# A change to a kernel

A Trainium2 kernel in raw Bass. Each change is traced through the code before it is run; then its result is given, and at the end why.

## The inputs

The reference program's inputs, by name, type and shape:

~~~text
L0_attn_x: float32 [4, 1024, 128]
L0_attn_W_in: float32 [128, 512]
L0_attn_conv_w: float32 [256, 4]
L0_attn_conv_b: float32 [256]
L0_attn_W_xproj: float32 [256, 40]
L0_attn_W_dt: float32 [8, 256]
L0_attn_b_dt: float32 [256]
L0_attn_A_log: float32 [256, 16]
L0_attn_D: float32 [256]
L0_attn_W_out: float32 [256, 128]
L0_ffn_wg: float32 [128, 8]
L0_ffn_w1: float32 [8, 128, 512]
L0_ffn_b1: float32 [8, 512]
L0_ffn_w2: float32 [8, 512, 128]
L0_ffn_b2: float32 [8, 128]
L1_attn_Wq: float32 [128, 128]
L1_attn_Wk: float32 [128, 128]
L1_attn_Wv: float32 [128, 128]
L1_attn_Wo: float32 [128, 128]
L1_attn_Wf1: float32 [128, 8]
L1_attn_Wf2: float32 [8, 128]
L1_attn_Wg1: float32 [128, 8]
L1_attn_Wg2: float32 [8, 128]
L1_attn_norm_weight: float32 [128]
L1_ffn_phi_w: float32 [2048, 128]
L1_ffn_phi_b: float32 [2048]
L1_ffn_expert_w: float32 [64, 128, 128]
L1_ffn_expert_b: float32 [64, 128]
~~~

## The kernel

This version passes the check below. Parts that the changes do not touch are left out, as marked.

~~~python
from contextlib import ExitStack
import numpy as np
import concourse.bass as bass
from concourse import mybir
F32 = mybir.dt.float32
BF16 = mybir.dt.bfloat16
U32 = mybir.dt.uint32
ALU = mybir.AluOpType
ACT = mybir.ActivationFunctionType
AX = mybir.AxisListType.X
P = 128
CHUNK = 512
EPS = 1e-5
LOWEST = -3.0e38
BATCH, TIME, D = 4, 1024, 128
TOKENS = BATCH * TIME
TILES = TOKENS // P
PER_BATCH = TIME // P
# ... lines 19 to 21 left out
E, K, H = 8, 2, 512
# ... lines 23 to 33 left out
NEXP, PSLOT = 64, 32
SOFT = NEXP * PSLOT
ST = SOFT // P
EPT = P // PSLOT
NH = NEXP // 2
UNITS = 2 * TILES
RING = 4
HW = SOFT // 2
# ... lines 42 to 50 left out
SP = 4
# ... lines 52 to 62 left out
def build(nc, a, out, disp, ytok, bvals, vrows, lrows):
    with ExitStack() as ctx:
        def sb(name, shape, dt=F32):
            return ctx.enter_context(nc.sbuf_tensor(name, shape, dt))
        sems = {}
        def sem(name):
            if name not in sems:
                sems[name] = ctx.enter_context(nc.semaphore(name))
            return sems[name]
# ... lines 72 to 77 left out
        X = sb("X", [P, TILES, D])
# ... lines 79 to 81 left out
        loads = [[], []]
        def resident(name, shape, src, dt=F32):
            t = sb("c_" + name, shape, dt)
            full = t[tuple(slice(None) for _ in shape)]
            loads[name not in ("ident", "rev", "wg", "row_id")].append((full, src))
            return t
        ident = resident("ident", [P, P], a["k_ident"])
# ... lines 89 to 92 left out
        b2 = resident("b2", [P, E, D], a["L0_ffn_b2"].partition_broadcast(P))
# ... lines 94 to 101 left out
        phiT = sb("c_phiT", [P, SOFT])
# ... lines 103 to 108 left out
        Wfg1 = resident("Wfg1", [P, P], a["h_Wfg1"])
        Wfg2 = resident("Wfg2", [P, 2, D], a["h_Wfg2"])
        norm_w = resident("norm_w", [P, 1], a["h_norm_w"])
# ... lines 112 to 117 stand in the diff
        eps = sb("eps", [P, 1])
        zero = sb("zero", [P, ROW])
        diag_D = sb("diag_D", [P, DT, P])
        W_bc3 = sb("W_bc3", [P, DT, LOW])
        one_row = sb("one_row", [P, LOW], BF16)
        A_neg = sb("A_neg", [P, DT, DS])
        stats = sb("stats", [P, TILES, 6])
        ln_s = sb("ln_s", [P, 9, TILES])
        stage = sb("stage", [P, HALVES, CHUNK])
        ARENA = 120 * 256
        arena = sb("arena", [P, ARENA])
        class Cut:
            def __init__(self):
                self.at = 0
            def __call__(self, shape, dt=F32):
                n = int(np.prod(shape))
# ... lines 134 to 146 left out
        cut = Cut()
        cut.at = ARENA - 6 * P
        setup_at = cut.at
        tri_f = cut([P])
# ... lines 151 to 156 stand in the diff
        dtile = cut([EC, PER_CHUNK, ROW])
        dT = stage
        hT = cut([EC, HB, CHUNK])
# ... lines 160 to 175 left out
        cut = Cut()
# ... lines 177 to 182 left out
        BCs = cut([TOKENS], BF16)
# ... lines 184 to 188 left out
        cut.at = 0
# ... lines 190 to 196 left out
        cut = Cut()
# ... lines 198 to 202 left out
        cut.at = NEXP * D + ST * D
# ... lines 204 to 216 left out
        vb.append(cut([TIME]))
# ... lines 218 to 220 left out
        cut = Cut()
        We = cut([NEXP, D])
        Lc = cut([RING, HW])
        mxC = [cut([TILES, PSLOT])]
        eb_at = cut.at
        eb = cut([ST, D])
        Ed = cut([RING, HW])
        Dd = cut([RING, HW])
# ... lines 229 to 233 left out
        mxC.append(cut([TILES, PSLOT]))
        cut.at = NEXP * D
        Yt = cut([ST, D])
        Lt = [cut([SOFT])]
        cut.at = eb_at
        Ec_last = cut([ST, P])
        Ec = [cut([ST, P]) for _ in range(RING - 1)] + [Ec_last]
        slotX = cut([SOFT])
# ... lines 242 to 247 stand in the diff
        part = [b2[:, j, :] for j in range(2)]
        lnz = b2[:, 2, :]
        Rz = [b2[:, 3 + j, :] for j in range(3)]
        def pbank(i, n=1):
            return ps[:, i, :] if n == 1 else ps[:, i:i + n, :].rearrange("p a b -> p (a b)")
# ... lines 253 to 259 left out
        def over(t, n):
            return t.unsqueeze(2).to_broadcast([t.shape[0], t.shape[1], n])
# ... lines 262 to 273 left out
        def stored_rows(s, u):
            return 16 * (2 + (UNITS // RING + 1) * s + u // RING + 1)
        def value_rows_stored(g):
            return 16 * (3 + (UNITS // RING if g < RING else 0))
        def loaded_rows(s, t):
            return 16 * (1 + SCANS // NB + (TILES + HD * BATCH) // NB * s + t // NB + 1)
# ... lines 280 to 312 left out
        def _(sp_):
            def tokens_in(b):
                sp_.dma_start(X[:, PER_BATCH * b:PER_BATCH * (b + 1), :],
                              a["L0_attn_x"][b].rearrange("(j p) d -> p j d", p=P)).then_inc(sem(f"row_in{b}"), 16)
            def clear_wide(t, name):
                n = 8 * t.shape[1]
                sp_.dma_start(t.rearrange("(p a c) d -> p a (c d)", p=P, c=8),
                              blank[:, 0:n].unsqueeze(1).to_broadcast([P, SLOTS // P // 8, n])).then_inc(sem(name), 16)
# ... lines 321 to 328 left out
            def clear(t, name):
                width = t.shape[1]
                sp_.dma_start(t.rearrange("(p a) d -> p a d", p=P),
                              zero[:, 0:width].unsqueeze(1).to_broadcast([P, SLOTS // P, width])).then_inc(sem(name), 16)
            for dst, src in loads[1]:
                sp_.dma_start(dst, src).then_inc(sem("consts1"), 16)
            def experts(m, k):
# ... lines 336 to 349 left out
                def rows(chunk, c, turned):
# ... lines 351 to 372 left out
                for g in range(TILES // GROUP):
                    sp_.dma_start(yg[:, GROUP * g:GROUP * (g + 1), :, :], yv[:, GROUP * g:GROUP * (g + 1), :, :])\
                        .then_inc(sem(f"got{g}"), 16)
# ... lines 376 to 386 left out
            for g in range(SCANS):
# ... lines 388 to 390 left out
                sp_.dma_start(Bs[:, g % NB, :], bvals[n, TIME * b:TIME * (b + 1)].partition_broadcast(P)).then_inc(sem(f"row_in{g % NB}"), 16)
            sp_.wait_ge(sem("scan_sum"), SCANS)
            sp_.dma_start(phiT[:, :], a["h_phi_wT"]).then_inc(sem("consts1"), 16)
            stage_end(sp_, 2)
            sp_.wait_ge(sem("phi_ps"), 4)
# ... lines 396 to 411 stand in the diff
                    if t >= len(Lt):
                        sp_.wait_ge(sem("LT"), 2 * (TILES * s + t - len(Lt) + 1))
                    elif q in (1, 2):
                        sp_.wait_ge(sem("xns"), TILES * s + TILES // 2 * q)
                    elif q == 3:
                        sp_.wait_ge(sem("Ed"), UNITS * (s + 1))
                        sp_.wait_ge(sem("Es"), UNITS * (s + 1))
                        sp_.wait_ge(sem("mD"), UNITS * (s + 1))
# ... lines 420 to 425 stand in the diff
                    half = slice(CHUNK * h, CHUNK * (h + 1))
                    sp_.wait_ge(sem("v_s"), 2 * b + h + 1)
                    sp_.dma_start(vrows[b][:, half], v_s[:, b % 2, half]).then_inc(sem(f"got{2 * b + h}"), 16)
                for h in range(HALVES):
                    sp_.wait_ge(sem(f"got{2 * b + h}"), value_rows_stored(2 * b + h))
                rows_by_v = vrows[b].rearrange("(h v) t -> v h t", v=HD)
                for v in range(HD):
# ... lines 433 to 435 left out
                    sp_.dma_start(vb[n % NB], rows_by_v[v].unsqueeze(1).to_broadcast([HEADS, HD, TIME]))\
                        .then_inc(sem(f"row_in{n % NB}"), 16)
# ... lines 438 to 453 left out
        def _(pool):
# ... lines 455 to 493 left out
            def step_size(v):
                b, h = v // 2, v % 2
                pool.wait_ge(sem("sp3"), v + 1)
                for d in range(DT):
                    part = slice(CHUNK * d, CHUNK * (d + 1))
                    pool.tensor_tensor(dlt[d][:, b * TIME + CHUNK * h:b * TIME + CHUNK * (h + 1)], sp_relu[:, v % SP, part],
                                       sp_ln[:, v % SP, part], ALU.add).then_inc(sem("delta"), 1)
            def input_term(g):
                b, d, n = unit(g)
                hold(pool, sem("dtu"), g // DS + 1)
                hold(pool, sem(f"row_in{g % NB}"), 16 * (g // NB + 2))
                if g >= NW:
                    hold(pool, sem("scan_sum"), g + 1 - NW)
                pool.tensor_tensor(w[g % NW], dtu[:, g // DS % 2, :], Bs[:, g % NB, :], ALU.mult).then_inc(sem("scan_in"), 1)
            def output_term(g):
                hold(pool, sem("scan"), g + 1)
                hold(pool, sem("Cs"), g // 2 + 1)
                pool.tensor_tensor(w[g % NW], w[g % NW], Cs[:, g // 2 % 2, :], ALU.mult).then_inc(sem("term_pool"), 1)
# ... lines 512 to 526 left out
            def soft(s, k, beside=None):
                base = UNITS * s
                def normalise(u, r):
                    hold(pool, sem("rD"), u + 1)
                    if not below(u, RING):
                        hold(pool, sem("slotX"), u + 1 - RING)
                    pool.tensor_tensor(Dd[:, r, :].rearrange("p (n q) -> p n q", q=PSLOT),
                                       Ed[:, r, :].rearrange("p (n q) -> p n q", q=PSLOT),
                                       over(rD[:, r, :], PSLOT), ALU.mult).then_inc(sem("Dd"), 1)
                def shift(u, r):
# ... lines 537 to 539 left out
                    pool.tensor_tensor(Ed[:, r, PSLOT * NA:].rearrange("p (n q) -> p n q", q=PSLOT),
                                       Lc[:, r, PSLOT * NA:].rearrange("p (n q) -> p n q", q=PSLOT),
                                       over(mD[:, r, NA:], PSLOT), ALU.add).then_inc(sem("Es"), 1)
# ... lines 543 to 546 left out
                        if beside and r == 1 and below(i, 1):
                            beside()
                        if not below(RING * i + r, 2):
                            normalise(u - 2, (r - 2) % RING)
# ... lines 551 to 562 stand in the diff
                pool.wait_ge(sem(f"row_in{n % NB}"), 16 * (SCANS // NB + 2 + (TILES + n) // NB))
                if v == 0:
                    pool.wait_ge(sem("kq"), 4 * b + 2)
                if n == IN_COMBINE:
# ... lines 567 to 569 left out
                pool.tensor_tensor(kv[n % NKV], k_s[:, b % 2, :], vb[n % NB], ALU.mult).then_inc(sem("scan_in"), 1)
            def query_term(n):
# ... lines 572 to 574 left out
                pool.tensor_tensor(kv[n % NKV], kv[n % NKV], q_s[:, n // HD % 2, :], ALU.mult).then_inc(sem("term_pool"), 1)
            def heads(y):
                for h in range(HALVES):
# ... lines 578 to 580 left out
                    pool.tensor_tensor(nrm[:, h, :], og[:, y % 2, CHUNK * h:CHUNK * (h + 1)], rms[:, h, :], ALU.mult)\
# ... lines 582 to 598 left out
        def _(act):
            chain = Chain(act, "act_chain")
# ... lines 601 to 617 left out
            def ln_copies(n, b, h, bank):
                c = 2 * b + h
                if n in KEPT:
                    hold(act, sem("ln_x"), 8 * n + c + 1)
                    act.activation(XN[:, ds(4 * c, 4), 0:D], stage[:, h, :].rearrange("p (j d) -> p j d", d=D),
                                   ACT.Copy).then_inc(sem("ln_keep"), 1)
                hold(act, sem("ln_T"), 8 * n + c + 1)
                rows = P - 1 if n == 3 else P
                act.activation(XT[0:rows, ds(b, 1), CONV_PAD + CHUNK * h:CONV_PAD + CHUNK * (h + 1)].rearrange("p a t -> p (a t)"),
                               pbank(bank)[0:rows, :], ACT.Copy).then_inc(sem("ln_XT"), 1)
# ... lines 628 to 640 left out
            def first_taps(v, h):
                for d in range(DT):
# ... lines 643 to 645 left out
                    act.activation(cacc[:, d, :], tap(d, h, 0), ACT.Copy, scale=conv_w[:, d, 0:1]).then_inc(sem(f"tap{d}"), 1)
            def experts(m, k):
# ... lines 648 to 654 left out
                if m == 0:
                    act.wait_ge(sem("consts1"), 16 * len(loads[1]))
# ... lines 657 to 663 left out
                def evac_T(v, c):
                    hold(act, sem("d_T"), v + 1)
                    act.activation(dT[:, c, :], pbank(c), ACT.Copy).then_inc(sem("dT"), 1)
# ... lines 667 to 716 left out
            def low_rank(v, b, h):
                hold(act, sem("bc_ps"), v + 1)
                act.activation(BCs[0:96, ds(b * TIME + CHUNK * h, CHUNK)], pbank(6 + h)[0:96, :], ACT.Copy).then_inc(sem("dts"), 1)
                if below(v, 1):
                    act.wait_ge(sem("ones"), 8)
                act.activation(dts[0:LOW - 96, ds(b, 1), CHUNK * h:CHUNK * (h + 1)].rearrange("p a t -> p (a t)"),
                               pbank(6 + h)[96:LOW, :], ACT.Copy).then_inc(sem("dts"), 1)
# ... lines 724 to 739 left out
            def output_gate(g):
# ... lines 741 to 745 left out
                act.activation(Cs[:, g // 2 % 2, :], pbank(0, 2), ACT.Copy).then_inc(sem("Cs"), 1)
# ... lines 747 to 763 left out
            def soft(s, k, beside=None, ahead=None):
                base = UNITS * s
                def copy_xt(t, r):
                    if not below(t, 2):
                        hold(act, sem("L"), base + 2 * t - 2)
                    act.activation(xts[:, r, :], XT[:, ds(t // PER_BATCH, 1), ds(CONV_PAD + (P * t) % TIME, P)]
                                   .rearrange("p a t -> p (a t)"), ACT.Copy).then_inc(sem("xts"), 1)
                def copy_xn(t, r):
                    if not below(t, 2):
                        hold(act, sem("slotX"), base + 2 * t - 2)
                    act.activation(xns[:, r, :], XN[:, ds(t, 1), 0:D].rearrange("p a d -> p (a d)"),
                                   ACT.Copy).then_inc(sem("xns"), 1)
                def copy_L(u, r):
                    hold(act, sem("L"), base + u + 1)
                    if not below(u, RING):
                        hold(act, sem("Es"), base + u + 1 - RING)
                        hold(act, sem("mD"), base + u + 1 - RING)
                        hold(act, sem(f"got{r}"), stored_rows(s, 0) - 16 + 16 // RING * (u - r))
                    act.activation(Lc[:, r, :], pbank(2 * (r % 2), 2), ACT.Copy).then_inc(sem("Lc"), 1)
                def units(i):
                    last = isinstance(i, int) and i == UNITS // RING - 1
                    for r in range(RING):
# ... lines 786 to 802 left out
                        act.activation(Ed[:, r, PSLOT * NA:], Ed[:, r, PSLOT * NA:], ACT.Exp).then_inc(sem("Ed"), 1)
# ... lines 804 to 818 left out
                def slots_root(h):
                    act.wait_ge(sem("slot_v"), 2 * s + h + 1)
                    chain(act.activation(slotB[:, 1024 * h:1024 * (h + 1)], pbank(4 + 2 * h, 2), ACT.Ln, bias=eps[:, :]))
# ... lines 822 to 830 left out
                def exp_T(t, p):
# ... lines 832 to 834 left out
                        act.wait_ge(sem("Yt"), 4 * (s + 1))
                    if p == 0 and t >= RING:
                        act.wait_ge(sem("Y"), v + 1 - RING)
                    act.activation(Ec[t % RING][:, 8 * p:8 * (p + 1), :].rearrange("p a b -> p (a b)"), pbank(2 * p, 2), ACT.Exp)\
                        .then_inc(sem("Ec"), 1)
                def inverse_sum(t):
                    v = first + t
                    act.wait_ge(sem("total"), v + 1)
                    act.activation(lnz, pbank(4)[:, 0:P], ACT.Ln).then_inc(sem("lnz"), 1)
                    act.wait_ge(sem("lnz"), v + 1)
# ... lines 845 to 850 stand in the diff
                exp_T(0, 1)
                slots_root(0)
                slots_root(1)
# ... lines 854 to 873 left out
                act.activation(Wo[:, :], Wo[:, :], ACT.Copy, scale=norm_w[:, 0:1]).then_inc(sem("Wo_w"), 1)
# ... lines 875 to 885 left out
            def value_rows(x):
                if x >= 2:
                    act.preload_act_table(ACT.Sigmoid)
                for h in range(HALVES):
                    act.wait_ge(sem("v_ps"), 2 * x + h + 1)
                    if x >= 2:
                        act.wait_ge(sem(f"got{2 * (x - 2) + h}"), value_rows_stored(2 * (x - 2) + h))
                    act.activation(v_s[:, x % 2, CHUNK * h:CHUNK * (h + 1)], gla_bank(x, "v", h), ACT.Copy).then_inc(sem("v_s"), 1)
            def low_rows(x):
                for h in range(HALVES):
                    act.wait_ge(sem("low_ps"), 2 * x + h + 1)
                    act.activation(low[:, h, :], gla_bank(x, "low", h), ACT.Copy).then_inc(sem("low"), 1)
# ... lines 898 to 918 left out
            def forget_bank(b):
# ... lines 920 to 924 left out
                act.activation(pbank(0, 2), f_s, ACT.Copy).then_inc(sem("f_bank"), 1)
            def query_bank(b):
# ... lines 927 to 929 left out
                act.activation(pbank(2, 2), q_s[:, b % 2, :], ACT.Copy).then_inc(sem("q_bank"), 1)
# ... lines 931 to 1017 left out
        def _(dve):
            chain = Chain(dve, "dve_chain")
# ... lines 1020 to 1031 left out
            def ln_shift(n, c):
                dve.wait_ge(sem("ln_rstd"), 8 * n + c + 1)
                dve.scalar_tensor_tensor(ln_s[:, 0, 4 * c:4 * (c + 1)], ln_s[:, 4, 4 * c:4 * (c + 1)], -1.0,
                                         ln_s[:, 7, 4 * c:4 * (c + 1)], ALU.mult, ALU.mult).then_inc(sem("ln_shift"), 1)
# ... lines 1036 to 1069 left out
            def locate(m, r, q=0):
# ... lines 1071 to 1091 left out
                dve.tensor_tensor(put_at[:, TILES * q + PER_CHUNK * c0:TILES * q + PER_CHUNK * c1], slot[:, q, ts], far[:, q, ts],
                                  ALU.add).then_inc(sem("slots"), 1)
# ... lines 1094 to 1101 left out
            for c in range(CHUNKS):
                if c % 2 == 0:
                    dve.wait_ge(sem(f"row_in{c // 2}"), 16)
                ln_statistics(0, c)
                if c == 1:
                    dve.wait_ge(sem("consts0"), 16 * len(loads[0]))
                    chain(dve.tensor_scalar(tri[:, :], tri_f, -1.0, None, ALU.add))
# ... lines 1109 to 1118 left out
            def derive():
                dve.wait_ge(sem("consts1"), 16 * len(loads[1]))
                for d in range(DT):
                    dve.tensor_scalar(diag_D[:, d, :], ident[:, :], D_skip[:, d:d + 1], None, ALU.mult)
                dve.tensor_copy(W_bc3[:, :, 96:96 + RANK], W_x[:, :, 0:RANK])
                dve.memset(W_bc3[:, :, 96 + RANK:97 + RANK], 0.0)
                dve.tensor_copy(W_bc3[:, :, 97 + RANK:LOW], W_x[:, :, RANK:RANK + DS])
                chain(dve.memset(one_row[:, :], 0.0))
# ... lines 1127 to 1132 stand in the diff
                d21, e2, den, gt1, gt2 = g1[4], g1[5], g1[6], g1[7], g1[8]
                ok = g64[1].rearrange("p (a b) -> p a b", b=TILES)
                dve.tensor_tensor(d21, g1[1], g1[0], ALU.subtract).then_inc(sem("gates"), 1)
                chain(dve.tensor_scalar(ok, place, CAP + 0.5, None, ALU.is_lt))
                dve.wait_ge(sem("g_exp"), m + 1)
                chain(dve.tensor_scalar(den, e2, 1.0, None, ALU.add))
                chain(dve.reciprocal(gt1, den))
                chain(dve.tensor_tensor(gt2, e2, gt1, ALU.mult))
                for q, g in enumerate((gt1, gt2)):
                    chain(dve.scalar_tensor_tensor(gate[:, q, :], g, 0.5, ok[:, q, :], ALU.mult, ALU.mult))
# ... lines 1143 to 1145 left out
                for g in range(TILES // PUT):
                    dve.wait_ge(sem(f"put{g}"), 16 * PUT * (K * m + 1))
                    ids = XN[:, PUT * g:PUT * (g + 1), D]
                    dve.tensor_scalar(ids, ids, 1.0, None, ALU.add).then_inc(sem("second"), 1)
                sbase = 16 * m
                def places(v, r, loaded, used):
                    rows = dtile[:, r % 2, :, D]
# ... lines 1153 to 1155 left out
                    dve.tensor_scalar(empty[:, r, :], rows, 0.5, FAR, ALU.is_lt, ALU.mult).then_inc(sem("empty"), 1)
                    dve.wait_ge(sem("empty"), v + 1)
                    dve.scalar_tensor_tensor(y_at[:, PER_CHUNK * r:PER_CHUNK * (r + 1)], rows, -1.0, empty[:, r, :], ALU.add, ALU.add)\
                        .then_inc(sem("y_at"), 1)
                def add_bias(n, r, e):
                    dve.wait_ge(sem("l2"), done(m, n))
                    dve.tensor_tensor(yo[:, r, :, :], pbank(6 + r % 2).rearrange("p (j d) -> p j d", d=D),
                                      b2[:, ds(e, 1), :].to_broadcast([P, PER_CHUNK, D]), ALU.add).then_inc(sem("y_out"), 1)
# ... lines 1164 to 1168 left out
                def chunks(i, first, last=False):
                    for r in range(YR):
                        p, c = r // 2, r % 2
                        v = sbase + 4 * i + r
                        for hb in (1, 3):
                            dve.wait_ge(sem("l1"), HB * v + hb + 1)
                            dve.tensor_scalar(hT[:, c, hb, :], pbank(2 + hb),
                                              b1[:, ds(2 * i + p, 1), hb:hb + 1].rearrange("p a b -> p (a b)"), 0.0,
                                              ALU.add, ALU.max).then_inc(sem("hT_dve"), 1)
# ... lines 1178 to 1207 left out
            def split_bc(v, b, h):
# ... lines 1209 to 1212 left out
                dve.tensor_tensor(bcf[0:96, :], pbank(6 + h)[0:96, :], S[0:96, :], ALU.subtract).then_inc(sem("bc_rest"), 1)
# ... lines 1214 to 1217 left out
                dve.tensor_tensor(S[64:96, :], bcf[64:96, :], bcm[64:96, :], ALU.subtract).then_inc(sem("BCs"), 1)
            def project(b, first):
                for h in range(HALVES):
                    v = 2 * b + h
                    for j in range(1, DCONV):
                        for d in range(DT):
                            dve.wait_ge(sem(f"tap{d}"), 3 * v + j)
                            dve.scalar_tensor_tensor(cacc[:, d, :], tap(d, h, j), conv_w[:, d, j:j + 1], cacc[:, d, :],
                                                     ALU.mult, ALU.add).then_inc(sem(f"conv{d}" if j == DCONV - 1 else f"tap{d}"), 1)
# ... lines 1227 to 1229 left out
            def magnitude(v):
# ... lines 1231 to 1236 left out
                dve.scalar_tensor_tensor(sp_ln[:, v % SP, :], sp_relu[:, v % SP, :], -2.0, x, ALU.mult, ALU.add).then_inc(sem("sp1"), 1)
# ... lines 1238 to 1247 left out
            def spread_steps_times_u(q):
# ... lines 1249 to 1251 left out
                dve.tensor_tensor(dtu[:, q % 2, :], pbank(0, 2), uc[:, d, b, :], ALU.mult).then_inc(sem("dtu"), 1)
# ... lines 1253 to 1257 left out
            def output_term(g):
                dve.wait_ge(sem("scan"), g + 1)
                dve.wait_ge(sem("bc"), g + 2)
                dve.tensor_tensor(w[g % NW], w[g % NW], pbank(0, 2), ALU.mult).then_inc(sem("term_dve"), 1)
            def gated(q):
                b, d = q // DT, q % DT
                dve.wait_ge(sem("scan_sum"), DS * (q + 1))
                dve.tensor_tensor(uc[:, d, b, :], pbank(6, 2), zs[:, d, b, :], ALU.mult).then_inc(sem("yz"), 1)
# ... lines 1266 to 1299 left out
            def soft(s, k, beside=None):
                base = UNITS * s
                def maxima(u, t, r):
                    dve.wait_ge(sem("Lc"), u + 1)
                    if not below(u, RING):
                        dve.wait_ge(sem("Es"), u + 1 - RING)
                    dve.tensor_reduce(mD[:, r, :], Lc[:, r, :].rearrange("p (n q) -> p n q", q=PSLOT), AX, ALU.max, negate=True)\
                        .then_inc(sem("mD"), 1)
                    dve.tensor_reduce(mxC[r % 2][:, ds(t, 1), :].rearrange("p a q -> p (a q)"),
                                      pbank(2 * (r % 2), 2).rearrange("p (n q) -> p q n", q=PSLOT), AX, ALU.max)\
                        .then_inc(sem("mxC"), 1)
                def sums(u, r):
                    dve.wait_ge(sem("Ed"), u + 1)
                    dve.tensor_reduce(sD[:, r, NA:], Ed[:, r, PSLOT * NA:].rearrange("p (n q) -> p n q", q=PSLOT), AX, ALU.add)\
# ... lines 1314 to 1316 left out
                def units(i):
                    for r in range(RING):
                        u = base + RING * i + r
                        maxima(u, 2 * i + r // 2, r)
                        if not below(RING * i + r, 1):
                            sums(u - 1, (r - 1) % RING)
                        if beside and r == 1 and below(i, 1):
                            beside()
# ... lines 1325 to 1331 stand in the diff
                                      ALU.max, ALU.min).then_inc(sem("clipped"), 1)
                for h in range(2):
                    dve.wait_ge(sem("slot_m"), 2 * s + h + 1)
                    dve.tensor_tensor(slotA[:, 1024 * h:1024 * (h + 1)], slotX[:, 1024 * h:1024 * (h + 1)], pbank(4 + 2 * h, 2),
                                      ALU.subtract).then_inc(sem("slot_c"), 1)
                first = TILES * s
# ... lines 1338 to 1346 stand in the diff
                        .then_inc(sem("C"), 1)
                def residual(t0, t1):
                    dve.wait_ge(sem("Y"), first + t1)
                    xb = X[:, t0:t1, :]
                    at = t0 % PER_CHUNK
                    dve.scalar_tensor_tensor(xb, token_bank(s, t0)[:, P * at:P * (at + t1 - t0)].rearrange("p (j d) -> p j d", d=D), 0.5,
                                             xb, ALU.mult, ALU.add).then_inc(sem("s_add"), 1)
# ... lines 1354 to 1358 left out
                def slot_scale(h):
                    dve.wait_ge(sem("slot_r"), 2 * s + h + 1)
                    dve.tensor_tensor(slotA[:, 1024 * h:1024 * (h + 1)], slotA[:, 1024 * h:1024 * (h + 1)],
                                      slotB[:, 1024 * h:1024 * (h + 1)], ALU.mult).then_inc(sem("slot_n"), 1)
                tree(0)
                slot_scale(0)
                slot_scale(1)
                tree(1)
                weigh(0)
                for g in range(4):
                    dve.wait_ge(sem("Yt_ps"), 4 * s + g + 1)
                    if g == 0:
                        dve.wait_ge(sem("we"), 16 * (1 + EPT) * (s + 1))
                    dve.tensor_tensor(Yt[:, 4 * g:4 * (g + 1), :], pbank(4 + g).rearrange("p (s h) -> p s h", h=D),
                                      eb[:, 4 * g:4 * (g + 1), :], ALU.add).then_inc(sem("Yt"), 1)
                tree(2)
                for t in range(FIRST, TILES):
                    weigh(t - 2)
                    c, step = (t - PER_CHUNK - LAG) // PER_CHUNK, (t - PER_CHUNK - LAG) % PER_CHUNK
# ... lines 1378 to 1381 left out
                    tree(t)
# ... lines 1383 to 1397 left out
            def silu_kq(x, j):
                t, c = ((k_s, 1.0), (q_s, float(HD) ** -0.5))[j]
                for h in range(HALVES):
                    dve.wait_ge(sem("kq_sig"), 4 * x + 2 * j + h + 1)
                    dve.scalar_tensor_tensor(t[:, x % 2, CHUNK * h:CHUNK * (h + 1)], gla_bank(x, "kq"[j], h), c, sg[:, h, :], ALU.mult, ALU.mult)\
# ... lines 1403 to 1410 left out
            def query_term(n):
                dve.wait_ge(sem("scan"), SCANS + n + 1)
                dve.wait_ge(sem("q_bank"), n // HD + 1)
                dve.tensor_tensor(kv[n % NKV], kv[n % NKV], pbank(2, 2), ALU.mult).then_inc(sem("term_dve"), 1)
            def gated(y):
                dve.wait_ge(sem("scan_sum"), SCANS + HD * (y + 1))
                dve.tensor_tensor(og[:, y % 2, :], g_s[:, y % 2, :], pbank(4, 2), ALU.mult).then_inc(sem("og"), 1)
            def attended(c):
                dve.wait_ge(sem("a_out"), c + 1)
                xb = X[:, 4 * c:4 * (c + 1), :]
                dve.tensor_tensor(xb, xb, pbank(6 + c % 2).rearrange("p (j d) -> p j d", d=D), ALU.add).then_inc(sem("a_add"), 1)
# ... lines 1422 to 1476 left out
        def _(pe):
            pe.wait_ge(sem("ones"), 7)
            pe.wait_ge(sem("consts0"), 16 * len(loads[0]))
# ... lines 1480 to 1534 left out
            def experts(m, k):
# ... lines 1536 to 1587 left out
                def weigh(g):
                    pe.wait_ge(sem(f"got{g}"), 16 * (m + 1))
# ... lines 1590 to 1675 left out
            def add(g):
# ... lines 1677 to 1729 left out
            pe.wait_ge(sem("consts1"), 16 * (len(loads[1]) + 1))
# ... lines 1731 to 1734 left out
            def soft(s, k, beside=None):
                base = UNITS * s
                pe.wait_ge(sem("consts1"), 16 * (len(loads[1]) + 2))
                pe.wait_ge(sem("x_one"), 16 * (s + 1))
                def logits(u, t, r):
# ... lines 1740 to 1742 left out
                    if not below(u, 2):
                        pe.wait_ge(sem("Lc"), u - 1)
                        pe.wait_ge(sem("mxC"), u - 1)
# ... lines 1746 to 1749 left out
                def gather(u, t, r, start, stop):
# ... lines 1751 to 1757 left out
                    ins.then_inc(sem("slotX"), 1)
# ... lines 1759 to 1770 left out
                for r in range(RING):
                    gather(base + UNITS - RING + r, TILES - 2 + r // 2, r, False, r >= 2)
                for h in range(2):
                    pe.wait_ge(sem("clipped"), 2 * s + h + 1)
                    for c in range(2):
                        at = 1024 * h + CHUNK * c
                        ins = pe.matmul(pbank(4 + 2 * h + c), mean_w[:, :], slotX[:, at:at + CHUNK], start=True, stop=True)
                    ins.then_inc(sem("slot_m"), 1)
                def slot_squares(h):
                    pe.wait_ge(sem("slot_sq"), 2 * s + h + 1)
                    for c in range(2):
                        at = 1024 * h + CHUNK * c
# ... lines 1783 to 1801 stand in the diff
                    pe.wait_ge(sem("tree"), v + 1)
                    if v:
                        pe.wait_ge(sem("Rz"), v)
                    if t == 0:
                        pe.wait_ge(sem("slot_r"), 2 * s + 1)
                    if t == 1:
                        pe.wait_ge(sem("Yt"), 4 * s + 1)
                    pe.matmul(pbank(4)[:, 0:P], same_p[:, :], part[t % 2], start=True, stop=True).then_inc(sem("total"), 1)
                def combine(t):
                    v, c, at = first + t, t // PER_CHUNK, t % PER_CHUNK
                    if t == 0:
                        pe.wait_ge(sem("Yt"), 4 * (s + 1))
# ... lines 1814 to 1817 left out
                    pe.wait_ge(sem("C"), v + 1)
                    for j in range(ST):
                        ins = pe.matmul(token_bank(s, t)[:, P * at:P * (at + 1)], Ec[t % RING][:, j, :], Yt[:, j, :],
                                        start=(j == 0), stop=(j == ST - 1))
                    ins.then_inc(sem("Y"), 1)
                def slot_outputs():
                    pe.wait_ge(sem("slot_r"), 2 * (s + 1))
                    pe.wait_ge(sem("we"), 16 * (1 + EPT) * (s + 1))
                    pe.wait_ge(sem("lnz"), first + 1)
                    for g in range(4):
                        pe.wait_ge(sem("slot_t"), 2 * s + g // 2 + 1)
                        for t in range(4):
                            for j in range(EPT):
                                n = EPT * (4 * g + t) + j
                                ins = pe.matmul(pbank(4 + g)[PSLOT * j:PSLOT * (j + 1), P * t:P * (t + 1)],
# ... lines 1833 to 1838 stand in the diff
                turn_logits(1)
                total(0)
                slot_outputs()
                turn_logits(2)
# ... lines 1843 to 1867 left out
            def values(x, halves=range(HALVES)):
                for h in halves:
                    if x == 0:
                        pe.wait_ge(sem("Ec"), 2 * TILES - 1)
# ... lines 1872 to 1879 left out
            def low_rank(x):
                for h in range(HALVES):
                    if x:
                        pe.wait_ge(sem("v_s"), 2 * x + h + 1)
                    else:
                        pe.wait_ge(sem("Ec"), 2 * TILES)
# ... lines 1886 to 1999 left out
def constants():
    i = np.arange(P)
    f = np.float32
    hs = np.zeros((P, HD, P), f)
# ... lines 2004 to 2006 left out
    return {
        "k_ident": np.eye(P, dtype=f),
        "k_tri": (i[:, None] <= i[None, :]).astype(f),
# ... lines 2010 to 2015 stand in the diff
        "k_head_mean": (i[:, None] // HD == i[None, :] // HD).astype(f) / HD,
        "k_head_sum": hs,
    }
def kernel(**inputs):
    import concourse.bacc as bacc
    from concourse.bass_utils import run_bass_kernel_spmd
    arr = {k: np.ascontiguousarray(v) for k, v in inputs.items()}
    col = lambda v: np.ascontiguousarray(v.reshape(-1, P).T)
    arrays = {k: arr[k] for k in (
        "L0_attn_x", "L0_attn_W_in", "L0_attn_conv_w", "L0_attn_W_xproj", "L0_attn_A_log", "L0_attn_W_out", "L0_ffn_wg",
        "L0_ffn_w1", "L0_ffn_w2", "L0_ffn_b2", "L1_attn_Wq", "L1_attn_Wk", "L1_attn_Wv", "L1_attn_Wo", "L1_ffn_phi_b", "L1_ffn_expert_w", "L1_ffn_expert_b")}
    arrays["h_b1"] = np.ascontiguousarray(arr["L0_ffn_b1"].reshape(E, HB, P).transpose(2, 0, 1))
    arrays["h_Wfg1"] = np.zeros((P, P), arr["L1_attn_Wf1"].dtype)
    arrays["h_Wfg1"][:, :HD], arrays["h_Wfg1"][:, HD:2 * HD] = arr["L1_attn_Wf1"], arr["L1_attn_Wg1"]
    arrays["h_Wfg2"] = np.zeros((P, 2, D), arr["L1_attn_Wf2"].dtype)
    arrays["h_Wfg2"][:HD, 0], arrays["h_Wfg2"][HD:2 * HD, 1] = arr["L1_attn_Wf2"], arr["L1_attn_Wg2"]
    arrays["h_conv_b"] = col(arr["L0_attn_conv_b"])
    arrays["h_W_dt"] = np.zeros((P, DI), arr["L0_attn_W_dt"].dtype)
    arrays["h_W_dt"][:RANK], arrays["h_W_dt"][RANK] = arr["L0_attn_W_dt"], arr["L0_attn_b_dt"]
    arrays["h_D"] = col(arr["L0_attn_D"])
    arrays["h_phi_wT"] = np.ascontiguousarray(arr["L1_ffn_phi_w"].T)
# ... lines 2037 to 2048 left out
    lrows = nc.dram_tensor("logit_rows", (TOKENS, SOFT), F32, kind="Internal").ap()
# ... lines 2050 to 2052 left out
~~~

## The check

Each version is built for the chip and then run in the instruction-level simulator with its race detector on. The run must end, and the outputs must be finite and agree with the reference within bounds. A version can fail by a data race, a semaphore race, a deadlock, NaN or inf, wrong values, a read of memory that it has not written, or a refusal by the build. The simulator fills memory that was never written with NaN and refuses most reads of bytes that still belong to an earlier tile.

## Change 1, to the kernel above

~~~diff
--- before.py
+++ after.py
@@ -112,6 +112,8 @@
         head_mean = resident("head_mean", [P, P], a["k_head_mean"])
         tri = sb("tri", [P, P], BF16)
         row32 = sb("row32", [96, 32], BF16)
+        identb = sb("identb", [P, P], BF16)
+        half_rows_of = sb("half_rows_of", [P, 2, P], BF16)
         onesb = sb("onesb", [P, P], BF16)
         mean_w = sb("mean_w", [P, P])
         segs = sb("segs", [P, 44 * E])
@@ -151,6 +153,8 @@
         row32_f = cut([32])[0:96, :]
         loads[0].append((tri_f, a["k_tri"]))
         loads[1].append((row32_f, a["k_row32"]))
+        halves_f = cut([2, PSLOT])
+        loads[1].append((halves_f, a["k_row_halves"]))
         cut = Cut()
         w1s = cut([2, H])
         w2s = cut([2, HB, D])
@@ -242,6 +246,9 @@
         slotA = cut([SOFT])
         slotB = cut([SOFT])
         Lt.append(cut([SOFT]))
+        mCT = cut([TOKENS // 2], BF16)
+        mCs = b2[:, :, :].rearrange("p a b -> p (a b)").bitcast(BF16).rearrange("p (t h q) -> p t h q", h=2, q=2 * PSLOT)
+        sums8 = slotX[:, 0:8 * P].rearrange("p (a b) -> p a b", b=P)
         XN_flat = XN[:, :, :].rearrange("p a b -> p (a b)")
         half_rows = TILES // 2 * ROW
         Lt = [Lt[1], XN_flat[:, 0:SOFT], XN_flat[:, half_rows:half_rows + SOFT], Lt[0]]
@@ -396,16 +403,15 @@
             sp_.dma_start(phiT[P - 1:P, :], a["L1_ffn_phi_b"].rearrange("(a e) -> a e", a=1)).then_inc(sem("consts1"), 16)
             experts(1, 2)
             def soft(s):
-                sp_.dma_start(We, a["L1_ffn_expert_w"].rearrange("n d h -> d n h")).then_inc(sem("we"), 16)
                 ebs = a["L1_ffn_expert_b"].rearrange("(s j) h -> j s h", j=EPT)
-                for j in range(EPT):
-                    sp_.dma_start(eb[PSLOT * j:PSLOT * (j + 1), :, :], ebs[j].partition_broadcast(PSLOT))\
-                        .then_inc(sem("we"), 16)
-                for u in range(UNITS):
-                    sp_.wait_ge(sem("Lc"), UNITS * s + u + 1)
-                    sp_.dma_start(lrows[P * (u // 2):P * (u // 2 + 1), HW * (u % 2):HW * (u % 2 + 1)], Lc[:, u % RING, :])\
-                        .then_inc(sem(f"got{u % RING}"), 16)
-                for t in range(TILES):
+                def expert_weights(i):
+                    if i < ST:
+                        sp_.dma_start(We[:, EPT * i:EPT * (i + 1), :],
+                                      a["L1_ffn_expert_w"][EPT * i:EPT * (i + 1), :, :].rearrange("n d h -> d n h")).then_inc(sem("we"), 16)
+                    elif i < ST + EPT:
+                        j = i - ST
+                        sp_.dma_start(eb[PSLOT * j:PSLOT * (j + 1), :, :], ebs[j].partition_broadcast(PSLOT)).then_inc(sem("we"), 16)
+                def load_rows(t):
                     q = t % len(Lt)
                     for u in (2 * t, 2 * t + 1):
                         sp_.wait_ge(sem(f"got{u % RING}"), stored_rows(s, u))
@@ -420,6 +426,17 @@
                         for r in range(RING):
                             sp_.wait_ge(sem(f"got{r}"), stored_rows(s, UNITS - 1))
                     sp_.dma_start(Lt[q], lrows[P * t:P * (t + 1), :]).then_inc(sem(f"row_in{q}"), 16)
+                for u in range(UNITS):
+                    sp_.wait_ge(sem("Lc"), UNITS * s + u + 1)
+                    sp_.dma_start(lrows[P * (u // 2):P * (u // 2 + 1), HW * (u % 2):HW * (u % 2 + 1)], Lc[:, u % RING, :])\
+                        .then_inc(sem(f"got{u % RING}"), 16)
+                    if u % 3 == 2:
+                        expert_weights(u // 3)
+                    if u == UNITS // 2 + PER_BATCH:
+                        load_rows(0)
+                        load_rows(1)
+                for t in range(2, TILES):
+                    load_rows(t)
             soft(0)
             for b in range(BATCH):
                 for h in range(HALVES):
@@ -551,12 +568,6 @@
                 dispatch_loop(pool, units)
                 for r in (2, 3):
                     normalise(base + UNITS - RING + r, r)
-                pool.wait_ge(sem("mx"), s + 1)
-                for t in range(TILES):
-                    rows = Lt[t % len(Lt)].rearrange("p (n q) -> p n q", q=PSLOT)
-                    pool.wait_ge(sem(f"row_in{t % len(Lt)}"), loaded_rows(s, t))
-                    pool.tensor_tensor(rows, rows, mxC[0][:, t, :].unsqueeze(1).to_broadcast([P, NEXP, PSLOT]), ALU.subtract)\
-                        .then_inc(sem("Lm"), 1)
             soft(0, 3)
             def product(n):
                 b, v = n // HD, n % HD
@@ -845,6 +856,11 @@
                     if t >= len(Rz):
                         act.wait_ge(sem("C"), v + 1 - len(Rz))
                     act.activation(Rz[t % len(Rz)], lnz, ACT.Exp, scale=-1.0).then_inc(sem("Rz"), 1)
+                def copy_maxima(g):
+                    act.wait_ge(sem("mCT_ps"), 2 * s + g + 1)
+                    act.activation(mCT[:, 1024 * g:1024 * (g + 1)], pbank(2 + g).bitcast(BF16), ACT.Copy).then_inc(sem("mCT"), 1)
+                copy_maxima(0)
+                copy_maxima(1)
                 slot_square(0)
                 exp_T(0, 0)
                 slot_square(1)
@@ -1127,6 +1143,10 @@
                 dve.memset(one_row[:, 96 + RANK:97 + RANK], 1.0 / P)
                 for j in range(3):
                     dve.tensor_copy(W_bc3[:, :, 32 * j:32 * (j + 1)], W_x[:, :, RANK:RANK + 32])
+                for h in range(2):
+                    dve.tensor_copy(half_rows_of[:, h, :].rearrange("p (j q) -> p j q", q=PSLOT),
+                                    halves_f[:, h, :].unsqueeze(1).to_broadcast([P, EPT, PSLOT]))
+                dve.tensor_copy(identb[:, :], ident[:, :])
                 chain(dve.tensor_copy(row32[:, :], row32_f))
             dve.wait_ge(sem("ones"), 4)
             def experts(m, k):
@@ -1325,7 +1345,12 @@
                 dispatch_loop(dve, units)
                 sums(base + UNITS - 1, RING - 1)
                 dve.wait_ge(sem("mxC"), UNITS * (s + 1))
-                dve.tensor_tensor(mxC[0], mxC[0], mxC[1], ALU.max).then_inc(sem("mx"), 1)
+                chain(dve.tensor_tensor(mxC[0], mxC[0], mxC[1], ALU.max))
+                by_half = mxC[0].rearrange("p (h t) q -> p t h q", h=2)
+                chain(dve.tensor_scalar(mCs[:, :, :, 0:PSLOT], by_half, -1.0, None, ALU.mult))
+                for h in range(2):
+                    dve.scalar_tensor_tensor(mCs[:, :, h, PSLOT:2 * PSLOT], by_half[:, :, h, :], -1.0, mCs[:, :, h, 0:PSLOT],
+                                             ALU.mult, ALU.subtract).then_inc(sem("mCs"), 1)
                 dve.wait_ge(sem("slotX"), UNITS * (s + 1))
                 for h in range(2):
                     dve.tensor_scalar(slotX[:, HW * h:HW * (h + 1)], pbank(4 + 2 * h, 2), -33000.0, 65000.0,
@@ -1338,9 +1363,15 @@
                 def tree(t):
                     v = first + t
                     dve.wait_ge(sem("Ec"), 2 * (v + 1))
+                    if v:
+                        dve.wait_ge(sem("tree"), v)
+                    E = Ec[t % RING]
+                    chain(dve.tensor_tensor(sums8, E[:, 0:8, :], E[:, 8:16, :], ALU.add))
+                    chain(dve.tensor_tensor(sums8[:, 0:4, :], sums8[:, 0:4, :], sums8[:, 4:8, :], ALU.add))
+                    chain(dve.tensor_tensor(sums8[:, 0:2, :], sums8[:, 0:2, :], sums8[:, 2:4, :], ALU.add))
                     if t >= 2:
                         dve.wait_ge(sem("total"), v - 1)
-                    dve.tensor_reduce(part[t % 2], Ec[t % RING].rearrange("p a b -> p b a"), AX, ALU.add).then_inc(sem("tree"), 1)
+                    dve.tensor_tensor(part[t % 2], sums8[:, 0, :], sums8[:, 1, :], ALU.add).then_inc(sem("tree"), 1)
                 def weigh(t):
                     dve.wait_ge(sem("Rz"), first + t + 1)
                     dve.tensor_tensor(Ec[t % RING], Ec[t % RING], Rz[t % len(Rz)].unsqueeze(1).to_broadcast([P, ST, P]), ALU.mult)\
@@ -1783,19 +1814,32 @@
                         ins = pe.matmul(pbank(4 + 2 * h + c), mean_w[:, :], slotB[:, at:at + CHUNK], start=True, stop=True)
                     ins.then_inc(sem("slot_v"), 1)
                 first = TILES * s
+                def turn_maxima():
+                    pe.wait_ge(sem("mCs"), 2 * (s + 1))
+                    pe.wait_ge(sem("Lc"), UNITS * (s + 1))
+                    for g in range(2):
+                        for j in range(8):
+                            ins = pe.transpose(pbank(2 + g).bitcast(BF16)[:, P * j:P * (j + 1)],
+                                               mCs[:, 8 * g + j, :, :].rearrange("p h q -> p (h q)"), identb[:, :])
+                        ins.then_inc(sem("mCT_ps"), 1)
                 def turn_logits(t):
                     v = first + t
-                    pe.wait_ge(sem("Lm"), v + 1)
+                    h, at_m = t // (TILES // 2), P * (t % (TILES // 2))
                     if t == 0:
-                        pe.wait_ge(sem("Lc"), UNITS * (s + 1))
-                        pe.wait_ge(sem("mxC"), UNITS * (s + 1))
+                        pe.wait_ge(sem("mCT"), 2 * (s + 1))
+                    maxima = mCT[:, at_m:at_m + P].unsqueeze(1).to_broadcast([P, 4, P])
                     for p in range(2):
                         if t:
                             pe.wait_ge(sem("Ec"), 2 * v + p - 1)
+                        for k in range(2):
+                            pe.matmul(pbank(2 * p + k), half_rows_of[:, h, :], maxima, start=True, stop=False)
+                        if p == 0:
+                            pe.wait_ge(sem(f"row_in{t % len(Lt)}"), loaded_rows(s, t))
                         for j in range(8):
                             at = 8 * p + j
-                            ins = pe.transpose(pbank(2 * p + j // 4)[:, P * (j % 4):P * (j % 4 + 1)],
-                                               Lt[t % len(Lt)][:, P * at:P * (at + 1)], ident[:, :])
+                            ins = pe.matmul(pbank(2 * p + j // 4)[:, P * (j % 4):P * (j % 4 + 1)],
+                                            Lt[t % len(Lt)][:, P * at:P * (at + 1)], ident[:, :],
+                                            start=False, stop=(j % 4 == 3), is_transpose=True)
                         ins.then_inc(sem("LT"), 1)
                 def total(t):
                     v = first + t
@@ -1833,6 +1877,7 @@
                                                 slotA[:, PSLOT * n:PSLOT * (n + 1)], We[:, n, :], start=True, stop=True,
                                                 skip_group_check=True)
                         ins.then_inc(sem("Yt_ps"), 1)
+                turn_maxima()
                 turn_logits(0)
                 slot_squares(0)
                 slot_squares(1)
@@ -2010,6 +2055,8 @@
         "k_row_id": (K * np.arange(TOKENS).reshape(P, TILES) + 1).astype(f),
         "k_rev": np.broadcast_to(np.arange(E, 0, -1).astype(f), (P, E)).copy(),
         "k_row32": (np.arange(96)[:, None] % 32 == np.arange(32)[None, :]).astype(f),
+        "k_row_halves": ((i[:, None, None] // 64 == np.arange(2)[None, :, None])
+                         & (i[:, None, None] % PSLOT == np.arange(PSLOT)[None, None, :])).astype(f),
         "k_center": (np.eye(P) - (i[:, None] == P - 1)).astype(f),
         "k_ones": np.ones((1, BATCH, TIME), f),
         "k_same_p": (i[:, None] % PSLOT == i[None, :] % PSLOT).astype(f),
~~~

### Trace

1. The diff, hunk by hunk.
 - SBUF gains `identb` and `half_rows_of`, both bf16.
 - Setup gains `halves_f` ([2, 32] words) and one more entry in `loads[1]`.
 - The arena gains `mCT`. `mCs` aliases `b2` as bf16, and `sums8` aliases `slotX`.
 - SP `soft`: the `We` load becomes 16 pieces, the four `eb` loads move to the end, and rows 0 and 1 load early. Semaphores: `we`, `got*`, `row_in*`.
 - Pool: the subtract loop is removed, with its `mx` and `row_in` waits and its `Lm` increments.
 - Act: `copy_maxima` reads banks 2 and 3 and increments `mCT`.
 - DVE: `derive` fills the new constants, `mCs` is built, and `tree` becomes halving adds.
 - PE: `turn_maxima` is added, and `turn_logits` adds maxima and turned logits in PSUM.
 - Constants gain `k_row_halves`.

2. Constants. `k_row_halves` broadcasts [128,2,1] with [128,1,32] to [128,2,32], which fits `halves_f`. The setup area has 768 words, of which 128 + 32 + 64 = 224 are used. Every printed wait on the list uses `len(loads[1])`, so it grows by itself. `derive` waits for the whole list before copying `halves_f`, so both new constants have a writer ahead of `mCs`.

3. Arena size. `We` 8192, `Lc` to 12288, `mxC[0]` to 13312 (`eb_at`). From `eb_at`: `Ec_last` to 15360, three `Ec` to 21504, `slotX` to 23552, `slotA` to 25600, `slotB` to 27648, `Lt` to 29696. `mCT` holds 2048 bf16, which is 1024 words, ending at 30720. `ARENA` is 120 * 256 = 30720, so it fits exactly. Any rounding inside `Cut` is in omitted lines.

4. Maxima layout. `b2` has 1024 words, or 2048 bf16 = 16 * 2 * 64, matching `mCs`. The first op writes hi = bf16(-m), and the second writes -m - hi. `chain` separates max, hi and lo. Turned, partition 64h + q holds hi for q < 32 and lo for 32 ≤ q < 64, and column block 8g + j holds tile 16h + 8g + j. `turn_logits` takes h = t // 16 and column 128 * (t % 16). For t = 0, 17 and 31 that gives (0, 0), (1, 128) and (1, 1920), all correct. The 0/1 matrix sums hi and lo for slot m % 32. The values agree.

5. Does `mCs` collide with `part`, `lnz` or `Rz`, which share `b2`? PE reads `mCs` before `mCT_ps`, Act copies before `mCT`, and the first `turn_logits` waits for `mCT` = 2. `tree(0)` needs `Ec`, which needs `LT`. The path is closed.

6. PSUM banks. `turn_maxima` writes banks 2 and 3 after `Lc` = 64 and `mCs` = 2, and the latter follows DVE's wait for `mxC` = 64. Both earlier readers are finished. Each bank takes 8 * 128 bf16, or 2 KiB. In `turn_logits`, a `start=True` matmul covers all 512 columns of a bank, and four fp32 transposes then add with `start=False`. The Trainium skill's PSUM page says that it is transposes of 1- or 2-byte elements that never accumulate; for fp32 ones it says that they set the bits. Whether the builder takes this mix is not settled by a printed line.

7. `tree`. DVE writes `sums8` over `slotX` only after `Ec`, well after the `slot_m` matmuls and DVE's own `slot_c` read. `chain` separates the in-place adds. 16 blocks become 8, 4, 2 and 1. Fine.

8. Early loads. At u = 40, SP calls `load_rows(0)` and `load_rows(1)`. They need `got0..3` at 48 (16 * 3), for stores issued at u = 0..3. Row 1 also needs `xns` 16, i.e. the first 16 tiles of XN copied out. The stores up to u = 40 are already issued, so `copy_L` is not held by SP there. Could this deadlock? No printed wait makes `xns` 16 depend on a store after u = 40.

9. Is the new count on `we` matched by its waits? Before, one `We` load and EPT = 4 `eb` loads gave 5 * 16 = 80, and both readers waited for `16 * (1 + EPT) * (s + 1)` = 80. Now `if u % 3 == 2: expert_weights(u // 3)` runs at u = 2, 5, ..., 62, so i = 0..20. i = 0..15 load four experts each (u = 2..47), i = 16..19 load `eb` (u = 50..59), and i = 20 does nothing. Twenty DMAs give 320.

10. The two waits lie outside every hunk. PE `slot_outputs` still has `pe.wait_ge(sem("we"), 16 * (1 + EPT) * (s + 1))`, and DVE has the same line at g == 0. Both wait for 80, a quarter of 320.

11. Does anything else order the DMAs? SP waits for `Lc` between them, which concerns Act's copies and not DMA completion. `slot_outputs` also waits for `slot_r`, `lnz` and `slot_t`. These lead back to `row_in0`, `LT` and the units, and none follows a `we` DMA's completion. SP never waits on `we` between pieces in the printed lines.

12. What does 80 mean, then? The Trainium skill's DMA page says that the up to 16 engines of a DMA finish independently, that completion is not FIFO per issuing engine, and that DMAs in flight on one semaphore can fill each other's counts. So 80 can be made of increments from any of the twenty DMAs. It does not say which pieces of `We` have landed, and it says nothing of `eb`. By contrast, `got{r}` and `row_in{q}` are kept to one load in flight per name by intervening waits.

13. The consequence reaches memory too. PE's `We[:, n, :]` for n up to 63 and DVE's `eb[:, 4 * g:...]` are unordered with the loads that write them. Even if the data has landed in a given run, no edge proves it. `Ec_last` over `eb` waits on `Yt`, which inherits the same gap.

14. Ranking. The stale threshold holds on every schedule: 80 against 320 on one semaphore with unordered increments. PE's wait in `slot_outputs` meets it before its matmuls read `We`, so the ambiguous wait should be reported ahead of the data race on `We` or `eb`. The fp32 transpose accumulation at build time is a smaller, unproven risk. The forecast is a semaphore race on `we`, with a data race as the next likeliest label.

Verdict before the run: it fails with a semaphore race (chance of passing: 5 in 100).

### Result

The version failed with a data race.

~~~text
RaceCondition: Single-core race (core 0)
READ(arena) without proper synchronization with prior op WRITE(arena) that updates we to 320, but this READ only waited on we >= 304. The prior op is SDMA packets on HWDGE queue of SP (qSPDynamicHW) engines 0,1,2,3,4,5,6,7,8,9,10,11,12,13,14,15 (#335 on engine 0).
Prior Instruction I-750 :  SP DMACopy out=[dt.float32@arena_set+2962432:[[30720, 32], [128, 16], [1, 128]]] in=[dt.float32@in_L1_ffn_expert_b_set+384:[[0, 32], [512, 16], [1, 128]]] queue=qSPDynamicHW mode=Copy oob_is_err=True cce_op=AluOpType.bypass single_packet=False ant_dge_precooked=True  update:S[we]+=16
Current Instruction I-9041 : DVE TensorTensor wait:S[we]>=80 out=[dt.float32@arena_set+8192:[[30720, 128], [1, 512]]] in=[dt.float32@ps_set+2048:[[4096, 128], [1, 512]], dt.float32@arena_set+13312:[[30720, 128], [1, 512]]] op=AluOpType.add  update:S[Yt]++1
~~~

## Trying a fix

Steps 9, 10 and 13 found it: DVE I-9041 waits for 80, while I-750, the last `eb` load, raises `we` to 320. Both readers need ST + EPT loads. The early row loads also stop ordering `Lc` stores 60 and 61 before `Yt`; DVE needs `got0` and `got1`.

~~~diff
--- before.py
+++ after.py
@@ -1400,5 +1400,7 @@
                     dve.wait_ge(sem("Yt_ps"), 4 * s + g + 1)
                     if g == 0:
-                        dve.wait_ge(sem("we"), 16 * (1 + EPT) * (s + 1))
+                        dve.wait_ge(sem("we"), 16 * (ST + EPT) * (s + 1))
+                        for r in range(2):
+                            dve.wait_ge(sem(f"got{r}"), stored_rows(s, UNITS - 1))
                     dve.tensor_tensor(Yt[:, 4 * g:4 * (g + 1), :], pbank(4 + g).rearrange("p (s h) -> p s h", h=D),
                                       eb[:, 4 * g:4 * (g + 1), :], ALU.add).then_inc(sem("Yt"), 1)
@@ -1867,5 +1869,5 @@
                 def slot_outputs():
                     pe.wait_ge(sem("slot_r"), 2 * (s + 1))
-                    pe.wait_ge(sem("we"), 16 * (1 + EPT) * (s + 1))
+                    pe.wait_ge(sem("we"), 16 * (ST + EPT) * (s + 1))
                     pe.wait_ge(sem("lnz"), first + 1)
                     for g in range(4):
~~~

Both `we` waits become 16 * 20 = 320, every increment. `Yt` spans words 8192 to 10240, the same as `Lc` slots 0 and 1; the added waits for 288 cover their last stores at u = 60 and 61. Those stores need only `Lc`, so no printed cycle appears, and later `got` increments follow `Ec` and thus the wait. The fp32 transpose accumulation and left-out lines remain the risk. Chance of passing: 82 in 100.

The patched version passed the check.

The run confirms that the patched version passes; it was not run on a chip. DVE's raised wait cures the reported race. The `got` waits and PE's raised wait were not tested alone, so neither is proven necessary. "Both readers need ST + EPT loads" is false of PE, which reads `We` alone; its wait also covers the `eb` loads, as it did in the kernel above. The forecast's "Those stores need only `Lc`" is false: SP, in order, first passes `load_rows(0)` and `load_rows(1)`, which wait for `got*` and `xns`. A separate semaphore for the `eb` loads would also serve.

## Why change 1 failed

A read needs a wait that covers the write: the Trainium skill's DMA page says that only the full count means that the data has landed. In the passing kernel the same expression was the full total.

The 304 likely comes indirectly. `copy_L` for u = 63 waits for `got3` at 32 + 4 * 60 = 272, which is store u = 59. SP issues `expert_weights(19)` just after that store, so 19 loads precede it.

The cover that the `got` waits replace likely rested on a second rule: within one ring, when a later DMA completes, an earlier one has finished reading. Row load 0 used to follow every store, and `Lm` waited for it through Pool, which likely protected `Lc` from the `Yt` write. Row loads 0 and 1 now precede stores u = 60 and 61. No run reported this pair.

A chip could be harmed: partitions 96 to 127 could add stale bytes in place of the bias (not run).

The trace in hindsight. Step 14 went wrong. Steps 9 and 10 counted 80 against 320 correctly, and step 13 named the `eb` read, but the ranking put a semaphore race on PE's wait first. The report is a data race at DVE's add.

Step 11 is false. It says that SP's `Lc` waits do not concern DMA completion and that nothing follows a `we` DMA. Yet `Lc` depends on `hold(act, sem(f"got{r}"), ...)` in `copy_L`. A completion increment lands after earlier writes from that engine, so store u = 59 vouches for the `we` loads before it. Following that chain would have shown all sixteen `We` pieces covered and only the last `eb` load left open. Step 13's unordered `We` therefore falls too.

So does step 12's "any of the twenty DMAs". SP issues load i = 6 at u = 20, after `copy_L` for u = 20 has waited for store u = 16, and loads 0 to 4 precede that store. The count has then reached 80, so the first 80 come from loads 0 to 5. The increments of load 19 are likewise ordered after those that the wait counts, so they make no semaphore race there.

No step set `Yt` against `Lc`. Both start at word 8192 by the printed `cut` lines. The patched version's `got` waits are for that pair.

To carry over. When one DMA is split into several on a semaphore, recompute every wait on its total, then follow other semaphores to find which loads remain uncovered. When loads move ahead of stores, check what those loads' completion used to vouch for.
